# A change to a kernel

A Trainium2 kernel in raw Bass. Each change is traced through the code before it is run; then its result is given, and at the end why.

## The inputs

The reference program's inputs, by name, type and shape:

~~~text
L0_attn_x: float32 [4, 512, 256]
L0_attn_Wq_down: float32 [256, 48]
L0_attn_q_norm_w: float32 [48]
L0_attn_Wq_up: float32 [48, 2048]
L0_attn_Wq_rope: float32 [256, 1024]
L0_attn_Wkv_down: float32 [256, 64]
L0_attn_kv_norm_w: float32 [64]
L0_attn_Wk_up: float32 [64, 2048]
L0_attn_Wv_up: float32 [64, 2048]
L0_attn_Wk_rope: float32 [256, 1024]
L0_attn_Wout: float32 [2048, 256]
L0_ffn_gate_w: float32 [16, 256]
L0_ffn_W1: float32 [16, 176, 256]
L0_ffn_W2: float32 [16, 256, 176]
L0_ffn_W3: float32 [16, 176, 256]
L0_ffn_Ws1: float32 [352, 256]
L0_ffn_Ws2: float32 [256, 352]
L0_ffn_Ws3: float32 [352, 256]
L0_c: float32 [4, 256]
L0_wmod: float32 [256, 1536]
~~~

## The kernel

This version passes the check below. Parts that the changes do not touch are left out, as marked.

~~~python
from contextlib import ExitStack
import math
import numpy as np
import concourse.bass as bass
from concourse import mybir
F32 = mybir.dt.float32
F32R = mybir.dt.float32r
F16 = mybir.dt.float16
I32 = mybir.dt.int32
U32 = mybir.dt.uint32
ALU = mybir.AluOpType
ACT = mybir.ActivationFunctionType
AX_X = mybir.AxisListType.X
P = 128
NB, SEQ, D = 4, 512, 256
TB = SEQ // P
NT = NB * TB
KD = D // P
H, HD, RD = 16, 128, 64
QL, KL = 48, 64
GH = 4
NG = H // GH
EPS_RMS, EPS_LN = 1e-6, 1e-5
SCALE = (HD + RD) ** -0.5
E, TOPK, EG, TOPG = 16, 4, 4, 2
FI = 176
FC = FI // 2
ES = E + 2
SLOT_TILES = NT * P * TOPK // P + E
X_W = D
X_DEST = D + E
XW = D + 2 * E
NOWHERE = NT * P * TOPK
PARTS_AHEAD = 8
CYCLE = 4
PACK = CYCLE + 2
assert SLOT_TILES % CYCLE == 0 and E ** PACK <= 2 ** 24
R_EARLY, R_TRI = 0, EG * EG
R_FULL = R_TRI + P
R_TILE = R_FULL + NT
R_TOKEN = R_TILE + SLOT_TILES
R_ALL = R_TOKEN + NT
# ... lines 43 to 61 stand in the diff
        at[8 * p + 2].append(("kl", p + LEAD))
        at[8 * p + 5].append(("ot", p - 1))
    for g in range(PAIRS // 2):
# ... lines 65 to 71 stand in the diff
assert AUX_N % 2 == 0
ASIDE = 1
LOGIT_ORDER = [b for b in range(NB) if b != ASIDE] + [ASIDE]
PADS = SLOT_TILES // NB
assert PADS * NB == SLOT_TILES
def program(nc, x, cT, wmod, wdn, wqup, wkup, wvup, wout, wrope, trig, eye, qnw_bc, kvw, kvw2, wgate, w13, w2,
            route, out):
    ctx = ExitStack()
    with ctx:
        def sb(name, shape, dt=F32):
            return ctx.enter_context(nc.sbuf_tensor(name, shape, dt))
        def sem(name):
            return ctx.enter_context(nc.semaphore(name))
        bank = [ctx.enter_context(nc.psum_tensor(f"bank{i}", [P, 512], F32)) for i in range(8)]
        score_bank, max_bank, out_bank, aux_bank = bank[0:2], bank[2:4], bank[4:6], bank[6:8]
# ... lines 87 to 91 left out
        ident = sb("ident", [P, P])
# ... lines 93 to 102 left out
        def sb2(name, shape, dt=F32):
            return attention.enter_context(nc.sbuf_tensor(name, shape, dt))
        trig_s = sb2("trig_s", [P, 2, SEQ])
        wr_hi = sb2("wr_hi", [P, KD, PAIRS, 2 * P], F32R)
        wr_lo = sb2("wr_lo", [P, KD, PAIRS, 2 * P], F32R)
        ab_hi = sb2("ab_hi", [P, H * KL], F32R)
        ab_lo = sb2("ab_lo", [P, H * KL], F32R)
# ... lines 110 to 112 left out
        mout = sb2("mout", [P, 2, H // 2, D], F32R)
        modT = sb2("modT", [P, 2, KD, NB])
        lat = sb2("lat", [P, NT, P])
        vals = sb2("vals", [P, NT, 2, VW], F16)
        h_st = sb2("h_st", [P, 2, KD, SEQ], F32R)
        lat_st = sb2("lat_st", [P, 2, 2, SEQ], F32R)
        before_qk = ExitStack()
        qk_raw = before_qk.enter_context(nc.sbuf_tensor("qk_raw", [P, 2, RING // 2 * 4 * SEQ], F32))
        before_qk.close()
        qk = sb2("qk", [P, RING, 2, 2, SEQ], F32R)
        o_tok = sb2("o_tok", [P, 2, TB, 2 * KL])
        pad = sb2("pad", [P, XW])
        halves = qk_raw[:]
        wr_raw = halves[:, 0]
        wout_s = halves[:, 1].rearrange("p (h d) -> p h d", h=H)
# ... lines 128 to 131 left out
        wqup_s = sb1("wqup_s", [P, H, QL])
        wkup_s = sb1("wkup_s", [P, H, KL])
        ab_f = sb1("ab_f", [KL, H * QL])
# ... lines 135 to 150 left out
        csil_bc = sb1("csil_bc", [P, KD, NB, P])
        h_f = sb1("h_f", [P, KD, SEQ])
        gabs, gsgn = h_f[:, 0, :], h_f[:, 1, :]
        wvup_s = sb1("wvup_s", [P, H, KL])
        kvw2_s = sb1("kvw2_s", [P, 1])
        xn = halves[:, 1, 0:2 * TB * D].rearrange("p (a t d) -> p a t d", a=2, t=TB)
        dsq = mod_o[:].rearrange("p a w n -> p (a w n)")[:, 0:2 * TB * (QL + KL)].rearrange("p (t n) -> p t n", t=2 * TB)
        def h_slot(b):
            return h_st if b == 0 else h_hl
        def ab_used(ab):
            return ab[0:KL].rearrange("p (h c) -> p h c", h=H)[:, :, 0:QL]
        def lat_slot(b):
            return lat_st[:, 0] if b == 0 else lat_hl
        first.close()
# ... lines 165 to 171 stand in the diff
        p_lo = sb2("p_lo", [P, TB, SEQ], F16)
        oT = sb2("oT", [P, 2, 2, SEQ], F32R)
        y_gate = sb2("y_gate", [P, 2, 2, D])
        attention.close()
        w_hi = sb("w_hi", [P, ES, KD, 2 * FI], F32R)
        loaded = ExitStack()
        w_raw = loaded.enter_context(nc.sbuf_tensor("w_raw", [P, ES, KD, 2 * FI], F32))
        loaded.close()
        w_lo = sb("w_lo", [P, ES, KD, 2 * FI], F32R)
        w2_p = sb("w2_p", [P, ES, 2, D])
        w2_s = w2_p[0:FC]
        h2T = w2_p[:, 0:4].rearrange("p e c n -> p (e c n)").rearrange("p (a k t) -> p a k t", a=2, k=KD)
        own_i = sb("own_i", [P, SLOT_TILES], I32)
        gw_s = sb("gw_s", [P, KD, E])
# ... lines 186 to 234 left out
        ygate = h2_flat[:, 6 * D:8 * D].rearrange("p (j n) -> p j n", j=2)
        ld_a, ld_b, ld_c, ld_d, ld_m, ld_v = (sem(n) for n in ("ld_a", "ld_b", "ld_c", "ld_d", "ld_m", "ld_v"))
        ld_x = [sem(f"ld_x{b}") for b in range(NB)]
        dve_c, pool_c = sem("dve_c"), sem("pool_c")
        c_exp, c_sil, mod_mm, mod_ev = sem("c_exp"), sem("c_sil"), sem("mod_mm"), sem("mod_ev")
        ab_mm, ab_ev = sem("ab_mm"), sem("ab_ev")
        m_mm, m_ev, g_mm, g_ev = sem("m_mm"), sem("m_ev"), sem("g_mm"), sem("g_ev")
        wr_h, wr_l, ab_h, ab_l = sem("wr_h"), sem("wr_l"), sem("ab_h"), sem("ab_l")
        zeroed = sem("zeroed")
        p_stat, p_rstd, p_xn, p_tr, p_h, p_hhi, p_hlo = (sem(n) for n in
            ("p_stat", "p_rstd", "p_xn", "p_tr", "p_h", "p_hhi", "p_hlo"))
        p_dn, p_ssq, p_rms, p_ncq, p_ctr, p_chi, p_clo, p_st, p_cst = (sem(n) for n in
            ("p_dn", "p_ssq", "p_rms", "p_ncq", "p_ctr", "p_chi", "p_clo", "p_st", "p_cst"))
        p_dnev = sem("p_dnev")
# ... lines 249 to 257 stand in the diff
        s_turn, s_eo, s_hi, s_lo, s_kl, s_ot, s_yg, s_x = (sem(n) for n in
            ("s_turn", "s_eo", "s_hi", "s_lo", "s_kl", "s_ot", "s_yg", "s_x"))
        stored, mb_mm, mb_ev, ld_f = (sem(n) for n in
            ("stored", "mb_mm", "mb_ev", "ld_f"))
        ld_w2 = sem("ld_w2")
        padded, pad_set, sent, masked, counted, listed, indexed, extended = (sem(n) for n in
            ("padded", "pad_set", "sent", "masked", "counted", "listed", "indexed", "extended"))
        z_x, z_hi, z_lo, z_h, z_sl, z_g, z_gt, z_gTc, z_y, z_zg = (sem(n) for n in
            ("z_x", "z_hi", "z_lo", "z_h", "z_sl", "z_g", "z_gt", "z_gTc", "z_y", "z_zg"))
        e_go, f_centred, f_h2p = sem("e_go"), sem("f_centred"), sem("f_h2p")
        z_now = sem("z_now")
        e_mul, e_sel, e_idx, e_yc = (sem(n) for n in ("e_mul", "e_sel", "e_idx", "e_yc"))
        ld_s = [sem(f"ld_s{j}") for j in range(CYCLE)]
        e_put = [sem(f"e_put{j}") for j in range(CYCLE)]
        ld_y = [sem(f"ld_y{j}") for j in range(PARTS_AHEAD)]
        y_half, y_sum, y_gat, y_add = sem("y_half"), sem("y_sum"), sem("y_gat"), sem("y_add")
        mb_st = [sem("mb_st0"), sem("mb_st1")]
        mb_ld = [sem("mb_ld0"), sem("mb_ld1")]
        ld_ws, ld_ws2, ld_w = sem("ld_ws"), sem("ld_ws2"), sem("ld_w")
        w_h, w_l, f_stat, f_rstd, f_h2, f_tr, f_h2T, f_lg, f_sg = (sem(n) for n in
            ("w_h", "w_l", "f_stat", "f_rstd", "f_h2", "f_tr", "f_h2T", "f_lg", "f_sg"))
        e_x, e_hi, e_lo, e_h, e_sl, e_g, e_gt, e_gTc, e_y = (sem(n) for n in
            ("e_x", "e_hi", "e_lo", "e_h", "e_sl", "e_g", "e_gt", "e_gTc", "e_y"))
        block = ctx.enter_context(nc.Block())
        def aux_count(i, k):
            return k + 1 if i is None else AUX_N * i + len(AUX_FIRST) + k + 1
# ... lines 284 to 291 stand in the diff
                return s_kl, pair_count(i, t[1]) + 1
            if t[0] == "ot":
                return s_ol, pair_count(i, t[1]) + 3
# ... lines 295 to 300 stand in the diff
            return 16 * FILLS * ((r // 2 if i is None else (PAIRS // 2) * i + r // 2) + 1)
        def of_rows(x):
            return slice(0, P) if x else slice(RD, P)
        def op_count(i, g, n):
            return PAIRS * i + 2 * (g + 1) + n
        def aux_tasks():
            k = 0
            for u in range(UNITS):
                for t in AUX_AT[u]:
                    yield u, k, t
                    k += 1
        AUX_K = {t: k for u, k, t in aux_tasks()}
        def prep_batch(i, r):
            return i if r < PAIRS else (i + 1) % NB
# ... lines 315 to 326 left out
        def expert_steps(engine, step, look_up=None):
            def ahead(first):
                return () if look_up is None else (look_up(first),)
# ... lines 330 to 349 left out
        def _(sp):
            sp.dma_start(cT_s[:], cT).then_inc(ld_a, 16)
            sp.dma_start(wmod_s[:, :, 0:2 * D], wmod[:, :, 0:2 * D]).then_inc(ld_a, 16)
            sp.dma_start(ident[:], eye).then_inc(ld_a, 16)
# ... lines 354 to 361 left out
            half_w = KD * PAIRS * 2 * P // 2
# ... lines 363 to 378 left out
                sp.dma_start(h_st[:].bitcast(F32).rearrange("p a k t -> p (a k t)"),
                             h_dram[bass.ds(b, 1)].rearrange("b p n -> (b p) n")).then_inc(staged_h, 16)
            def stage_latents(b, par):
                sp.dma_start(lat_st[:].bitcast(F32).rearrange("p z a t -> p z (a t)")[:, bass.ds(par, 1), :],
                             lat_dram[bass.ds(b, 1)].rearrange("b p n -> p b n")).then_inc(staged_l, 16)
            def fill(i, r):
                done, z = filled[r % 2], r % 2
                for w in range(2):
                    sp.wait_ge(s_eo, 2 * pair_count(i, r) + w + 1)
                    for x in range(2):
                        for h in range(2):
                            sp.dma_start(rows_f[RD + 32 * w:RD + 32 * (w + 1), z, x, h],
                                         turns[32 * (2 * x + h):32 * (2 * x + h + 1), 0, w]).then_inc(done, 16)
                    if w == 0:
# ... lines 393 to 398 stand in the diff
                if i is None:
                    sp.wait_ge(*((m_mm, 4) if s >= 2 else (wr_l, 1)))
                else:
# ... lines 402 to 407 stand in the diff
                sp.dma_start(lat_dram[b], lat_slot(b).bitcast(F32).rearrange("p a t -> p (a t)"))\
                    .then_inc(p_st0 if b == 0 else p_cst, 16)
            def store_modulations(b):
                sp.wait_ge(mb_ev, b + 1)
                sp.dma_start(mod_dram[b], mod_o[:, b % 2].rearrange("p a n -> p (a n)")).then_inc(mb_st[b % 2], 16)
            store_latents(1)
            store_latents(0)
            for b in range(2):
                store_modulations(b)
                store_latents(2 + b)
            store_modulations(2)
            fill_latents(None, 0)
            fill_latents(None, 1)
            fill(None, 0)
            store_modulations(3)
            store_inputs(0)
            fill(None, 1)
# ... lines 425 to 430 stand in the diff
            for q in mb_st:
                sp.wait_ge(q, 32)
            sp.wait_ge(pad_set, 3)
            with sp.Fori(0, NB) as i:
                for q in q_lat:
# ... lines 436 to 453 stand in the diff
            sp.wait_ge(staged_h, 16 * NB)
            sp.wait_ge(staged_l, 16 * NB)
            for q in q_lat:
                sp.wait_ge(q, 16 * (NB + 1))
            for z in range(2):
                sp.wait_ge(filled[z], fills(NB, LEAD - 1 - (LEAD - 1 - z) % 2))
            sp.wait_ge(s_x, PAIRS * NB + 4)
            for b in range(NB):
                if b >= 2:
                    sp.wait_ge(*modulated(b - 2))
                sp.dma_start(modb[:, b % 2].rearrange("p a n -> p (a n)"), mod_dram[b]).then_inc(mb_ld[b % 2], 16)
                if b == 0:
                    sp.wait_ge(padded, 16 * NB)
                    sp.dma_start(gw_s[:], wgate).then_inc(ld_f, 16)
# ... lines 468 to 503 left out
        def _(pe):
            def mm3(dst, l_hi, l_lo, r_hi, r_lo, start, stop):
                pe.matmul(dst, l_hi, r_hi, start=start, stop=False)
                pe.matmul(dst, l_hi, r_lo, start=False, stop=False)
                return pe.matmul(dst, l_lo, r_hi, start=False, stop=stop)
            pe.wait_ge(ld_a, 48)
            pe.wait_ge(c_sil, 1)
            for w in range(2):
                for c in range(KD):
                    for k in range(KD):
                        mm = pe.matmul(aux_bank[0][:, (w * KD + c) * NB:(w * KD + c + 1) * NB],
                                       wmod_s[:, k, w * D + c * P:w * D + (c + 1) * P],
                                       csil[:, k, :], start=(k == 0), stop=(k == KD - 1))
            mm.then_inc(mod_mm, 1)
            def down(b):
# ... lines 519 to 521 left out
                for t in range(TB):
                    for k in range(KD):
                        mm = pe.matmul(out_bank[b % 2][:, t * P:t * P + QL + KL], h_f[:, k, t * P:(t + 1) * P],
                                       wdn_s[:, k, :], start=(k == 0), stop=(k == KD - 1))
                mm.then_inc(p_dn, 1)
            def turn_latents(b):
# ... lines 528 to 530 left out
                for t in range(TB):
                    mm = pe.transpose(max_bank[b % 2][:, t * P:(t + 1) * P], lat[:, b * TB + t, :], ident[:])
                mm.then_inc(p_ctr, 1)
            pe.wait_ge(mod_ev, 1)
            for b in range(NB):
                pe.wait_ge(p_xn, b + 1)
                for k in range(KD):
                    if b > 0:
                        pe.wait_ge(p_h, KD * (b - 1) + k + 1)
                    for t in range(TB):
                        mm = pe.transpose(aux_bank[k][:, t * P:(t + 1) * P], xn[:, b % 2, t, k * P:(k + 1) * P], ident[:])
                    mm.then_inc(p_tr, 1)
# ... lines 543 to 549 left out
            for h in range(H):
                mm = pe.matmul(out_bank[h // 8][0:KL, (h % 8) * QL:(h % 8 + 1) * QL], wkup_s[:, h, :],
                               wqup_s[:, h, :], start=True, stop=True)
                if h % 8 == 7:
                    mm.then_inc(ab_mm, 1)
            def row_modulations(b):
                for z, chunks in enumerate(((2, 5), (3, 4))):
                    if b > 0:
                        pe.wait_ge(mb_ev if z else g_ev, b)
                    for w in range(2):
                        for k in range(KD):
                            mm = pe.matmul(score_bank[z][:, w * D:(w + 1) * D], csil_bc[:, k, b, :],
                                           wmod_s[:, k, chunks[w] * D:(chunks[w] + 1) * D],
                                           start=(k == 0), stop=(k == KD - 1))
                    mm.then_inc(mb_mm if z else g_mm, 1)
            def aux(i, k, t):
                dst = aux_home(i, k)
                if i is None and k >= 2:
                    pe.wait_ge(*read_out(None, AUX_FIRST[k - 2]))
# ... lines 569 to 576 stand in the diff
                        pe.wait_ge(staged_h, 16 * (i + 1))
                    g = r % PAIRS
                    of = slice(w * P, (w + 1) * P)
                    for c in range(KD):
                        mm = mm3(dst[:], wr_hi[:, c, g, of], wr_lo[:, c, g, of],
                                 h_st[:, 0, c, :], h_st[:, 1, c, :], c == 0, c == KD - 1)
                elif t[0] == "kl":
                    r = t[1]
                    if i is not None and r == PAIRS:
                        pe.wait_ge(staged_l, 16 * (i + 1))
                    g = r % PAIRS
                    par = 0 if i is None else prep_batch(i, r) % 2
# ... lines 589 to 600 stand in the diff
                    for q in range(TB):
                        mm = pe.transpose(dst[:, q * P:(q + 1) * P], o_tok[:, p % 2, q, :], ident[:])
                else:
                    _, g, n = t
                    if n == 0:
                        pe.wait_ge(s_ol, pair_count(i, 2 * g + 1) + 3)
                    g2 = 2 * g % PAIRS
                    for q in range(2):
                        for pp in range(2):
                            tok = slice((2 * n + q) * P, (2 * n + q + 1) * P)
                            mm = mm3(dst[:, q * D:(q + 1) * D], oT[:, pp, 0, tok], oT[:, pp, 1, tok],
                                     mout[:, 0, g2 + pp, :],
                                     mout[:, 1, g2 + pp, :], pp == 0, pp == 1)
                mm.then_inc(aux_done, 1)
            def score_max(i, k):
                s, q = k // TB, k % TB
                if q == 0:
                    pe.wait_ge(s_hi, 2 * (head_count(i, s) + 1))
                    if s % H < RING:
                        pe.wait_ge(q_lat[s % RING], 16 * ((0 if i is None else i) + s // H + 1))
                if i is not None:
# ... lines 622 to 634 stand in the diff
                    pe.wait_ge(s_exp, w - 1)
                tok = slice(c * P, (c + 1) * P)
                mm3(score_bank[w % 2][:], qk[:, s % RING, 1, 0, tok], qk[:, s % RING, 1, 1, tok],
                    qk[:, s % RING, 0, 0, :], qk[:, s % RING, 0, 1, :], True, True).then_inc(s_score, 1)
            def weigh_values(i, u):
                s, c = u // TB, u % TB
                pe.wait_ge(s_pl, UNITS * i + u + 1)
                if c == 0:
                    pe.wait_ge(s_norm, H * i + s + 1)
                for q in range(TB):
                    tok = slice(q * P, (q + 1) * P)
                    for n, (p, a) in enumerate(((p_hi, 0), (p_lo, 0), (p_hi, 1))):
                        mm = pe.matmul(out_bank[s % 2][:, q * VW:(q + 1) * VW], p[:, c, tok],
                                       vals[:, bass.ds(i * TB + c, 1), a, :].rearrange("p t n -> p (t n)"),
                                       start=(c == 0 and q == 0 and n == 0), stop=(c == TB - 1 and q == TB - 1 and n == 2),
                                       skip_group_check=True)
                mm.then_inc(s_pv, 1)
            pe.wait_ge(ab_ev, 2)
            pe.wait_ge(p_clo, 1)
            pe.wait_ge(ld_m, 16)
            pe.wait_ge(c_sil, 2)
            pe.wait_ge(wr_l, 1)
            pe.wait_ge(wr_h, 1)
# ... lines 658 to 664 stand in the diff
                if k < 2:
                    turn_latents(2 + k)
            pe.wait_ge(ld_v, 48)
            for q in range(4):
                if q >= 2:
                    pe.wait_ge(m_ev, q - 1)
                for pr in range(2 * q, 2 * q + 2):
                    for s in range(2):
                        mm = pe.matmul(out_bank[q % 2][s * KL:(s + 1) * KL, (pr % 2) * D:(pr % 2 + 1) * D],
                                       wvup_s[:, 2 * pr + s, :], wout_s[:, 2 * pr + s, :], start=True, stop=True)
                mm.then_inc(m_mm, 1)
# ... lines 676 to 685 stand in the diff
            pe.wait_ge(s_kl, LEAD)
            pe.wait_ge(spared, 4)
            pe.wait_ge(v_l, 1)
            with pe.Fori(0, NB) as i:
# ... lines 690 to 702 stand in the diff
            pe.wait_ge(ld_f, 32)
            def turn_inputs(n):
                pe.wait_ge(*modulated(LOGIT_ORDER[n]))
                if n >= 2:
                    pe.wait_ge(f_h2T, n - 1)
                for k in range(KD):
                    for t in range(TB):
                        mm = pe.transpose(bank[(0, 3)[n % 2] + k][:, t * P:(t + 1) * P],
                                          h2[:, LOGIT_ORDER[n] * TB + t, k * P:(k + 1) * P], ident[:])
                mm.then_inc(f_tr, 1)
            def logits(n):
                pe.wait_ge(f_h2T, n + 1)
                if n >= 2:
                    pe.wait_ge(f_sg, n - 1)
                for t in range(TB):
                    at = (LOGIT_ORDER[n] * TB + t) * E
                    for k in range(KD):
                        mm = pe.matmul(bank[(2, 5)[n % 2]][:, at:at + E], h2T[:, n % 2, k, t * P:(t + 1) * P],
                                       gw_s[:, k, :], start=(k == 0), stop=(k == KD - 1))
                mm.then_inc(f_lg, 1)
# ... lines 723 to 728 left out
            def inner_products(par, h_par, w_hi_e, w_lo_e):
                for k in range(KD):
                    tok = slice(k * P, (k + 1) * P)
                    mm = mm3(h_bank[h_par][:, 0:2 * FI], x_hl[:, par, 0, tok], x_hl[:, par, 1, tok],
                             w_hi_e(k), w_lo_e(k), k == 0, k == KD - 1)
                return mm
            def turn_gated(par):
                for c in range(2):
                    mm = pe.transpose(g_bank[par][0:FC, c * P:(c + 1) * P], g_s[:, par, c * FC:(c + 1) * FC], ident[:])
                return mm
            def shared_position(t, par):
# ... lines 740 to 755 left out
                def outer(c):
# ... lines 757 to 761 left out
                    for h in range(2):
                        mm = pe.matmul(y_bank[par][:, 0:D], gT[:, c, h, :], w2_s[:, E + c, h, :],
                                       start=(c == 0 and h == 0), stop=(c == 1 and h == 1))
                    if c == 1:
                        mm.then_inc(z_y, 1)
                if within(t + 2, NT):
# ... lines 768 to 770 left out
                    for k in range(KD):
                        mm = pe.transpose(x_bank[par][:, k * P:(k + 1) * P], x_now[:, k * P:(k + 1) * P], ident[:])
                    mm.then_inc(z_x, 1)
# ... lines 774 to 805 left out
            def expert_position(n, j, experts):
# ... lines 807 to 810 left out
                if within(n + 3, SLOT_TILES):
# ... lines 812 to 817 left out
                    for k in range(KD):
                        mm = pe.transpose(x_bank[jm % 2][:, k * P:(k + 1) * P], xs[:, jm, k * P:(k + 1) * P], ident[:])
                    mm.then_inc(e_x, 1)
# ... lines 821 to 838 left out
                if within(n, SLOT_TILES):
# ... lines 840 to 845 left out
                    for h in range(2):
                        mm = pe.matmul(y_bank[j % 2][:, 0:D], gT[:, j % 2, h, :],
                                       w2_s[:, bass.ds(expert, 1), h, :].rearrange("p a n -> p (a n)"),
                                       start=(h == 0), stop=(h == 1))
                    mm.then_inc(e_y, 1)
            expert_steps(pe, expert_position, expert_numbers)
        @block.vector
        def _(dve):
# ... lines 854 to 906 left out
            def split_latents(b):
# ... lines 908 to 910 left out
                dve.tensor_tensor(lat_slot(b)[:, 1, :], max_bank[b % 2][:], lat_slot(b)[:, 0, :].bitcast(F32),
# ... lines 912 to 947 left out
            dve.tensor_tensor(ab_used(ab_lo), ab_f[:].rearrange("p (h c) -> p h c", h=H), ab_used(ab_hi).bitcast(F32), ALU.subtract)\
# ... lines 949 to 976 left out
            dve.memset(o_tok[:, 1], 0.0).then_inc(s_norm, 1)
            dve.memset(vals[:, :, 0, KL:], V_UP)
            dve.memset(idle[:, 2:3], 0.0).then_inc(s_ol, 1)
            dve.memset(vals[:, :, 1, KL:], 0.0).then_inc(s_norm, 1)
            def turn(i, k, t):
                _, w, r = t
                src = aux_home(i, k)
                if w == 0 and (i is not None or r > 0):
                    dve.wait_ge(filled[(r - 1) % 2], fills(i, r - 1))
                dve.wait_ge(aux_done, aux_count(i, k))
                dve.tensor_tensor(turns[:, w, w], src[:], trig_s[:, 0], ALU.mult)
                dve.tensor_tensor(turns[:, w, 1 - w], src[:], trig_s[:, 1], ALU.mult).then_inc(s_turn, 1)
            def low_rows(i, s, x):
                rows = of_rows(x)
                dve.wait_ge(s_hi, 2 * head_count(i, s) + 2 - x)
                dve.tensor_tensor(qk[rows, s % RING, x, 1, :], rows_f[rows, (s // 2) % 2, x, s % 2, :],
                                  qk[rows, s % RING, x, 0, :].bitcast(F32), ALU.subtract).then_inc(s_lo, 1)
            def low_outputs(i, k, p):
                dve.wait_ge(s_ot, pair_count(i, p) + 2)
                dve.tensor_tensor(oT[:, p % 2, 1, :], aux_home(i, k)[:], oT[:, p % 2, 0, :].bitcast(F32), ALU.subtract)\
                    .then_inc(s_ol, 1)
            def gated(i, k, t):
                _, g, n = t
                dve.wait_ge(aux_done, aux_count(i, k))
                dve.wait_ge(s_x, op_count(i, g, n) + 1)
                dve.tensor_tensor(y_gate[:, n], aux_home(i, k)[:].rearrange("p (q n) -> p q n", q=2),
                                  gate[:, bass.ds(out_slot(i, g), 1), 0, :].to_broadcast([P, 2, D]),
                                  ALU.mult).then_inc(s_yg, 1)
            def row_max(i, k):
                q = k % TB
                dve.wait_ge(s_mm, (0 if i is None else UNITS * i) + k + 1)
                dve.tensor_reduce(nmax[:, k % MAXES:k % MAXES + 1], max_bank[q % 2][:], AX_X, ALU.max, negate=True)\
                    .then_inc(s_max, 1)
            def normalise(i, s):
                dve.wait_ge(s_pv, UNITS * i + TB * (s + 1))
                of_head = out_bank[s % 2][:, 0:TB * VW].rearrange("p (q c) -> p q c", q=TB)
                dve.reciprocal(rinv[:, s % 2, :].unsqueeze(2), of_head[:, :, KL:KL + 1]).then_inc(s_rinv, 1)
                dve.wait_ge(s_rinv, H * i + s + 1)
                hh = s % 2
                dve.tensor_tensor(o_tok[:, (s // 2) % 2, :, hh * KL:(hh + 1) * KL], of_head[:, :, 0:KL],
                                  rinv[:, s % 2, :].unsqueeze(2).to_broadcast([P, TB, KL]), ALU.mult).then_inc(s_norm, 1)
            dve.wait_ge(p_hhi, NB)
            dve.wait_ge(p_hlo, NB)
            turn(None, 0, AUX_FIRST[0])
            row_modulations(0)
            split_latents(2)
            turn(None, 1, AUX_FIRST[1])
# ... lines 1024 to 1026 left out
            turn(None, 3, AUX_FIRST[3])
            row_modulations(3)
            turn(None, 4, AUX_FIRST[4])
            for s in range(2):
                low_rows(None, s, 1)
                low_rows(None, s, 0)
            turn(None, 6, AUX_FIRST[6])
            turn(None, 7, AUX_FIRST[7])
            for q in mb_st:
                dve.wait_ge(q, 32)
            value_weights()
            low_rows(None, 2, 1)
            low_rows(None, 2, 0)
            for k in range(MAX_AHEAD):
                row_max(None, k)
            dve.tensor_scalar(vals[:, :, 0, 0:KL], lat[:, :, 0:KL], V_UP, None, ALU.mult).then_inc(v_h, 1)
            dve.wait_ge(v_h, 1)
            dve.scalar_tensor_tensor(out=vals[:, :, 1, 0:KL], in0=lat[:, :, 0:KL], scalar=V_UP, in1=vals[:, :, 0, 0:KL],
                                     op0=ALU.mult, op1=ALU.subtract).then_inc(v_l, 1)
# ... lines 1046 to 1053 stand in the diff
                        if t[0] == "op":
                            gated(i, AUX_K[t], t)
                    if u % 8 == 6:
                        low_outputs(i, AUX_K[("ot", u // 8 - 1)], u // 8 - 1)
                    if u % TB == TB - 1:
                        normalise(i, u // TB)
            def second_statistics(first_b, last_b):
                for t in range(first_b * TB, last_b * TB):
                    ins = dve.bn_stats(bst2[:, t, :], xa[:, TB + t, :])
                chain(ins)
                for t in range(first_b * TB, last_b * TB):
                    ins = dve.bn_aggr(mv2[:, t, :], bst2[:, t, :])
                ins.then_inc(f_stat, 1)
            dve.wait_ge(s_x, PAIRS * NB + 2)
# ... lines 1068 to 1071 left out
            dve.wait_ge(s_x, PAIRS * NB + 4)
            dve.wait_ge(s_norm, H * NB + 2)
            second_statistics(NB - 1, NB)
            for z in range(2):
                dve.wait_ge(filled[z], fills(NB, LEAD - 1 - (LEAD - 1 - z) % 2))
# ... lines 1077 to 1117 left out
            while step < E:
                dst = pre[:, n % 2]
                dve.tensor_copy(dst[:, :, 0:step], src[:, :, 0:step])
                chain(dve.tensor_tensor(dst[:, :, step:], src[:, :, step:], src[:, :, 0:E - step], ALU.add))
                src, n, step = dst, n + 1, 2 * step
# ... lines 1123 to 1133 left out
            while step < E:
                dst = pre[:, n % 2]
                dve.tensor_copy(dst[:, :, 0:step], src[:, :, 0:step])
                chain(dve.tensor_tensor(dst[:, :, step:], src[:, :, step:], src[:, :, 0:E - step], ALU.add))
                src, n, step = dst, n + 1, 2 * step
# ... lines 1139 to 1148 left out
            while step < NT:
                dst = pre[:, n % 2]
                dve.tensor_copy(dst[:, 0:step, :], src[:, 0:step, :])
                chain(dve.tensor_tensor(dst[:, step:, :], src[:, step:, :], src[:, 0:NT - step, :], ALU.add))
                src, n, step = dst, n + 1, 2 * step
# ... lines 1154 to 1187 left out
            for d in range(PACK - 2, -1, -1):
                dst = packed_f[:, d % 2, :]
                chain(dve.scalar_tensor_tensor(out=dst, in0=src, scalar=float(E), in1=own_f[:, d:d + digits],
                                               op0=ALU.mult, op1=ALU.add))
                src = dst
# ... lines 1193 to 1279 left out
        def _(act):
            act.wait_ge(ld_a, 48)
            act.activation(cexp[:], cT_s[:], ACT.Exp, scale=-1.0).then_inc(c_exp, 1)
            def split_latents(b):
                act.wait_ge(p_ctr, b + 1)
                if b > 1:
                    act.wait_ge(p_cst, 16 * (b - 1))
                act.activation(lat_slot(b)[:, 0], max_bank[b % 2][:], ACT.Copy).then_inc(p_chi, 1)
            for b in range(NB):
                act.wait_ge(p_h, KD * (b + 1))
                if b > 1:
                    act.wait_ge(p_st, 16 * (b - 1))
                act.activation(h_slot(b)[:, 0], h_f[:], ACT.Copy).then_inc(p_hhi, 1)
            act.wait_ge(zeroed, 2)
            split_latents(0)
            act.wait_ge(ld_b, 48)
            act.activation(wr_hi[:].rearrange("p k g n -> p (k g n)"), wr_raw, ACT.Copy).then_inc(wr_h, 1)
            act.wait_ge(ab_ev, 2)
            act.activation(ab_used(ab_hi), ab_f[:].rearrange("p (h c) -> p h c", h=H), ACT.Copy).then_inc(ab_h, 1)
            act.wait_ge(p_st, 16 * (NB - 1))
# ... lines 1300 to 1308 stand in the diff
                act.wait_ge(aux_done, aux_count(i, k))
                act.activation(kl_f[:], aux_home(i, k)[:], ACT.Copy).then_inc(s_kl, 1)
            def high_rows(i, s, x):
                rows = of_rows(x)
                if x:
                    act.wait_ge(filled[(s // 2) % 2], fills(i, s // 2))
                    if i is not None:
                        act.wait_ge(s_score, UNITS * i + TB * (s - RING + 1) + 1)
                act.activation(qk[rows, s % RING, x, 0, :], rows_f[rows, (s // 2) % 2, x, s % 2, :], ACT.Copy).then_inc(s_hi, 1)
            def high_outputs(i, k, p):
                act.wait_ge(aux_done, aux_count(i, k))
                act.activation(oT[:, p % 2, 0, :], aux_home(i, k)[:], ACT.Copy).then_inc(s_ot, 1)
            def exponentials(i, u):
                act.wait_ge(s_score, (0 if i is None else UNITS * i) + u + 1)
                act.activation(p_hi[:, u % TB, :], score_bank[u % 2][:], ACT.Exp, bias=log_up[:, 0:1], scale=SCALE)
                if i is not None:
                    act.wait_ge(s_pl, UNITS * i + u - 1)
                elif u >= 2:
                    act.wait_ge(s_pl, u - 1)
                act.activation(p_f[:, u % 2, :], score_bank[u % 2][:], ACT.Exp, bias=log_up[:, 0:1], scale=SCALE)\
                    .then_inc(s_exp, 1)
            act.wait_ge(p_cst, 16 * (NB - 1))
            key_latents(None, 2, 0)
            key_latents(None, 5, 1)
            act.wait_ge(spared, 1)
            for s in range(2):
                high_rows(None, s, 1)
                high_rows(None, s, 0)
            key_latents(None, 8, 2)
            for q in mb_st:
                act.wait_ge(q, 32)
            for q in range(4):
                act.wait_ge(m_mm, q + 1)
                act.activation(mout[:, 0, 2 * q:2 * q + 2, :], out_bank[q % 2][:].rearrange("p (a n) -> p a n", a=2),
                               ACT.Copy, scale=kvw2_s[:, 0:1]).then_inc(m_h, 1)
# ... lines 1344 to 1360 stand in the diff
                    if u % 8 == 5:
                        high_outputs(i, AUX_K[("ot", u // 8 - 1)], u // 8 - 1)
            high_outputs(NB, 0, -1)
            def gate_exponentials(n):
                b = LOGIT_ORDER[n]
                act.wait_ge(f_lg, n + 1)
                act.activation(sg[:, b * TB:(b + 1) * TB, :], bank[(2, 5)[n % 2]][:, b * TB * E:(b + 1) * TB * E]
                               .rearrange("p (t e) -> p t e", t=TB), ACT.Exp, scale=-1.0).then_inc(f_sg, 1)
            for n in range(NB):
                act.wait_ge(f_tr, n + 1)
                if n >= 2:
                    act.wait_ge(f_lg, n - 1)
                for k in range(KD):
                    ins = act.activation(h2T[:, n % 2, k, :], bank[(0, 3)[n % 2] + k][:], ACT.Copy)
# ... lines 1375 to 1379 left out
            act.activation(w_hi[:, E:], w_raw[:, E:], ACT.Copy).then_inc(w_h, 1)
# ... lines 1381 to 1383 left out
            def fetch(t):
                act.activation(x_now[:], h2[:, bass.ds(t, 1), 0:D].rearrange("p a n -> p (a n)"), ACT.Copy).then_inc(z_now, 1)
            fetch(0)
            def shared_position(t, par):
                if within(t + 2, NT):
# ... lines 1389 to 1391 left out
                    act.activation(x_hl[:, par, 0, :], x_bank[par][:, 0:D], ACT.Copy).then_inc(z_hi, 1)
# ... lines 1393 to 1400 left out
                if within(t, NT):
                    if static(t) and t == 0:
                        act.wait_ge(ld_w, 64)
                    act.activation(w_hi[:, bass.ds(t, 1)].rearrange("p a k n -> p (a k n)"),
                                   w_raw[:, bass.ds(t, 1)].rearrange("p a k n -> p (a k n)"), ACT.Copy).then_inc(w_h, 1)
            shared_steps(act, shared_position)
            def expert_position(n, j):
                if within(n + 3, SLOT_TILES):
# ... lines 1409 to 1414 left out
                    act.activation(x_hl[:, par, 0, :], x_bank[par][:, 0:D], ACT.Copy).then_inc(e_hi, 1)
# ... lines 1416 to 1423 left out
                if within(n, SLOT_TILES):
# ... lines 1425 to 1427 left out
                    act.activation(ys[:, j], y_bank[j % 2][:, 0:D], ACT.Copy).then_inc(e_yc, 1)
            expert_steps(act, expert_position)
        @block.gpsimd
        def _(pool):
# ... lines 1432 to 1483 left out
            def spare_rows(z):
                pool.memset(qk[0:SPARE, 2 * z:2 * z + 2, 0].bitcast(F32), 0.0).then_inc(spared, 1)
            def key_rows():
                pool.memset(rows_f[0:SPARE, :, 1], 0.0).then_inc(spare_c, 1)
                pool.wait_ge(spare_c, 1)
                pool.memset(rows_f[0:1, :, 1], 1.0).then_inc(spared, 1)
            def low_probs(i, u):
                pool.wait_ge(s_exp, (0 if i is None else UNITS * i) + u + 1)
# ... lines 1492 to 1503 left out
            pool.memset(oT[:, 0].bitcast(F32), 0.0).then_inc(spared, 1)
            for u in range(AHEAD):
                low_probs(None, u)
            with pool.Fori(0, NB) as i:
                for u in range(UNITS):
                    low_probs(i, u + AHEAD)
                    if u % 8 == 2:
                        rotate(i, u // 8 + LEAD)
                    for t in AUX_AT[u]:
# ... lines 1513 to 1564 left out
def lay_out(inputs):
# ... lines 1566 to 1568 left out
    def heads(w, r):
        return w.reshape(r, H, HD).transpose(2, 1, 0)
    def rotary(w):
        return w.reshape(D, PAIRS, 2, RD // 2, 2).transpose(0, 1, 4, 2, 3)
    r = np.stack([rotary(a["L0_attn_Wq_rope"]), rotary(a["L0_attn_Wk_rope"])], axis=3).reshape(D, PAIRS * 2 * P)
    out = {
# ... lines 1575 to 1581 left out
        "wout": a["L0_attn_Wout"].reshape(H, HD, D).transpose(1, 0, 2),
# ... lines 1583 to 1598 left out
def kernel(**inputs):
# ... lines 1600 to 1603 left out
    args = {n: nc.dram_tensor(f"in_{n}", a.shape, mybir.dt.from_np(a.dtype), kind="ExternalInput").ap()
            for n, a in arrays.items()}
    args["out"] = nc.dram_tensor("out_x", (NT * P, D), F32, kind="ExternalOutput").ap()
# ... lines 1607 to 1609 left out
~~~

## The check

Each version is built for the chip and then run in the instruction-level simulator with its race detector on. The run must end, and the outputs must be finite and agree with the reference within bounds. A version can fail by a data race, a semaphore race, a deadlock, NaN or inf, wrong values, a read of memory that it has not written, or a refusal by the build. The simulator fills memory that was never written with NaN and refuses most reads of bytes that still belong to an earlier tile. The race detector takes semaphore waits and drains, with what follows from them, as order. Queue order serves between TensorE's matmuls and transposes, except in the row-tile case below; on another engine it does not order a compute instruction's write after an earlier compute instruction's read, whatever the distance. It also counts as data races, when nothing orders them, two engines on one PSUM bank and 32-partition quadrant, reads included; two matmuls from different row tiles of one tiling mode into one bank and quadrant; and two Pool instructions in which different Q7 cores both read or both write the same 16 partitions, the cores being counted from each operand's start partition. A wait on an engine's compute instruction covers its earlier compute instructions. Most reads of SBUF or PSUM bytes last written under another tensor's name are refused, padding included.

## Change 1, to the kernel above

~~~diff
--- before.py
+++ after.py
@@ -43,19 +43,17 @@
 UNITS = H * TB
 PAIRS = H // 2
 AHEAD = 3
-MAX_AHEAD = 2 * TB
+MAX_AHEAD = 2 * TB + 1
 SPARE = P - RD - QL
 LATENTS = KL + QL
 VW = KL + 2
-MAXES = 2 * TB
+MAXES = 4 * TB
 RING = 4
 FILLS = 10
 LEAD = 3
 P_UP, V_UP = 1024.0, 1024.0
 def aux_plan():
     at = {u: [] for u in range(UNITS)}
-    for s in range(H):
-        at[TB * s].append(("sh", s + 1))
     for p in range(PAIRS):
         at[8 * p].append(("pr", 0, p + LEAD))
         at[8 * p + 1].append(("pr", 1, p + LEAD))
@@ -65,7 +63,7 @@
         for n in range(2):
             at[16 * g + 7 + n].append(("op", g - 1, n))
     return at
-AUX_FIRST = [t for r in range(LEAD) for t in (("pr", 0, r), ("pr", 1, r), ("kl", r))] + [("sh", 0)]
+AUX_FIRST = [t for r in range(LEAD) for t in (("pr", 0, r), ("pr", 1, r), ("kl", r))]
 AUX_AT = aux_plan()
 AUX_LIST = [t for u in range(UNITS) for t in AUX_AT[u]]
 AUX_N = len(AUX_LIST)
@@ -165,7 +163,7 @@
         turns = sb2("turns", [P, 2, 2, SEQ])
         rows_f = sb2("rows_f", [P, 2, 2, 2, SEQ])
         kl_f = sb2("kl_f", [P, SEQ])
-        nmax = sb2("nmax", [P, MAXES])
+        nmax = sb2("nmax", [P, MAXES], F32R)
         rinv = sb2("rinv", [P, 2, TB])
         p_f = sb2("p_f", [P, 2, SEQ])
         p_hi = sb2("p_hi", [P, TB, SEQ], F16)
@@ -249,9 +247,10 @@
         staged_h, staged_l, p_st0 = sem("staged_h"), sem("staged_l"), sem("p_st0")
         filled = [sem("filled0"), sem("filled1")]
         q_lat = [sem(f"q_lat{j}") for j in range(RING)]
-        s_score, s_max, s_exp, s_mm, s_sh, s_pv, s_norm, s_rinv = (sem(n) for n in
-            ("s_score", "s_max", "s_exp", "s_mm", "s_sh", "s_pv", "s_norm", "s_rinv"))
+        s_score, s_max, s_exp, s_mm, s_pv, s_norm, s_rinv = (sem(n) for n in
+            ("s_score", "s_max", "s_exp", "s_mm", "s_pv", "s_norm", "s_rinv"))
         s_pl, v_h, v_l, log_set = (sem(n) for n in ("s_pl", "v_h", "v_l", "log_set"))
+        s_sh = [sem("s_sh0"), sem("s_sh1")]
         spared, spare_c = sem("spared"), sem("spare_c")
         aux_done = sem("aux_done")
         s_ol, m_h = sem("s_ol"), sem("m_h")
@@ -284,8 +283,6 @@
         def aux_home(i, k):
             return aux_bank[(k if i is None else len(AUX_FIRST) + k) % 2]
         def read_out(i, t):
-            if t[0] == "sh":
-                return s_sh, head_count(i, t[1]) + 1
             if t[0] == "pr":
                 return s_turn, 2 * pair_count(i, t[2]) + t[1] + 1
             if t[0] == "kl":
@@ -295,6 +292,8 @@
             return s_yg, op_count(i, t[1], t[2]) + 1
         def head_count(i, s):
             return s if i is None else H * i + s
+        def shifts(i, s):
+            return 16 * ((s // 2 if i is None else PAIRS * i + s // 2) + 1)
         def pair_count(i, r):
             return r if i is None else PAIRS * i + r
         def fills(i, r):
@@ -393,6 +392,10 @@
                         sp.wait_ge(s_kl, pair_count(i, r) + 1)
                         for h in range(2):
                             sp.dma_start(rows_f[SPARE:RD, z, 1, h], kl_f[h * KL:h * KL + QL]).then_inc(done, 16)
+            def prepare(i, p):
+                shift_row(i, 2 * p + 2)
+                fill(i, p + LEAD)
+                shift_row(i, 2 * p + 3)
             def fill_latents(i, s):
                 par = 0 if i is None else (i + 1) % 2
                 latents = lat_st[KL:LATENTS].bitcast(F32).rearrange("p z a t -> p z (a t)")[:, bass.ds(par, 1), :]
@@ -402,6 +405,11 @@
                     sp.wait_ge(s_score, UNITS * i + TB * (s - RING + 1))
                 sp.dma_start(qk[SPARE:RD, s % RING, 0].bitcast(F32).rearrange("p a t -> p (a t)").unsqueeze(1), latents)\
                     .then_inc(q_lat[s % RING], 16)
+            def shift_row(i, s):
+                sp.wait_ge(s_max, (0 if i is None else UNITS * i) + TB * (s + 1))
+                at = TB * s % MAXES
+                sp.dma_start(qk[0:1, s % RING, 0, 1, :].bitcast(F32),
+                             nmax[:, at:at + TB].bitcast(F32)).then_inc(s_sh[s % 2], 16)
             def store_latents(b):
                 sp.wait_ge(p_chi, b + 1)
                 sp.wait_ge(p_clo, b + 1)
@@ -425,6 +433,8 @@
             fill_latents(None, 2)
             fill_latents(None, 3)
             fill(None, 2)
+            shift_row(None, 0)
+            shift_row(None, 1)
             sp.wait_ge(p_st, 16 * (NB - 1))
             sp.wait_ge(p_cst, 16 * (NB - 1))
             sp.wait_ge(p_st0, 32)
@@ -436,18 +446,20 @@
                     sp.wait_ge(q, 16 * (i + 1))
                 sp.wait_ge(aux_done, aux_count(i, 0))
                 stage_latents((i + 1) % NB, (i + 1) % 2)
-                for r in range(LEAD, PAIRS - 1):
-                    fill(i, r)
+                for p in range(4):
+                    prepare(i, p)
+                shift_row(i, 10)
                 sp.wait_ge(aux_done, aux_count(i, AUX_K[("pr", 1, PAIRS - 1)]))
                 stage_inputs((i + 1) % NB)
                 fill(i, PAIRS - 1)
-                fill(i, PAIRS)
+                shift_row(i, 11)
+                prepare(i, 5)
                 sp.wait_ge(staged_l, 16 * (i + 1))
                 fill_latents(i, H)
-                fill(i, PAIRS + 1)
+                prepare(i, 6)
                 fill_latents(i, H + 1)
                 fill_latents(i, H + 2)
-                fill(i, PAIRS + 2)
+                prepare(i, 7)
                 fill_latents(i, H + 3)
                 sp.dma_start(slots[bass.ds(i * (PADS * P), PADS * P)].rearrange("(s p) n -> p s n", p=P),
                              pad[:].unsqueeze(1).to_broadcast([P, PADS, XW])).then_inc(padded, 16)
@@ -569,8 +581,8 @@
                 elif i is not None and k >= 2:
                     pe.wait_ge(*read_out(i, (LAST if isinstance(i, int) else AUX_LIST)[k - 2]))
                 elif i is not None:
-                    kind, s = AUX_LIST[AUX_N - 2 + k]
-                    pe.wait_ge(*read_out(i, (kind, s - (H if kind == "sh" else PAIRS))))
+                    kind, r = AUX_LIST[AUX_N - 2 + k]
+                    pe.wait_ge(*read_out(i, (kind, r - PAIRS)))
                 if t[0] == "pr":
                     _, w, r = t
                     if i is not None and r == PAIRS and w == 0:
@@ -589,12 +601,6 @@
                     mm = mm3(dst[:], ab_hi[:, g * P:(g + 1) * P], ab_lo[:, g * P:(g + 1) * P],
                              lat_st[:, bass.ds(par, 1), 0, :].rearrange("p a n -> p (a n)"),
                              lat_st[:, bass.ds(par, 1), 1, :].rearrange("p a n -> p (a n)"), True, True)
-                elif t[0] == "sh":
-                    s = t[1]
-                    pe.wait_ge(s_max, (0 if i is None else UNITS * i) + TB * (s + 1))
-                    for q in range(TB):
-                        at = (TB * s + q) % MAXES
-                        mm = pe.transpose(dst[0:1, q * P:(q + 1) * P], nmax[:, at:at + 1], ident[:])
                 elif t[0] == "ot":
                     p = t[1]
                     pe.wait_ge(s_norm, H * i + 2 * p + 4)
@@ -622,13 +628,13 @@
                     pe.wait_ge(s_max, UNITS * i + k - 1)
                 elif k >= 2:
                     pe.wait_ge(s_max, k - 1)
-                pe.matmul(max_bank[q % 2][:], qk[:, s % RING, 0, 0, q * P:(q + 1) * P], qk[:, s % RING, 1, 0, :],
+                pe.matmul(max_bank[q % 2][:], qk[:, s % RING, 0, 0, :].rearrange("k (p t) -> k t p", t=TB)[:, q, :], qk[:, s % RING, 1, 0, :],
                           start=True, stop=True).then_inc(s_mm, 1)
             def score(i, w):
                 s, c = w // TB, w % TB
                 if c == 0:
                     pe.wait_ge(s_lo, 2 * (head_count(i, s) + 1))
-                    pe.wait_ge(s_sh, head_count(i, s) + 1)
+                    pe.wait_ge(s_sh[s % 2], shifts(i, s))
                 if i is not None:
                     pe.wait_ge(s_exp, UNITS * i + w - 1)
                 elif w >= 2:
@@ -658,7 +664,7 @@
             pe.wait_ge(ab_h, 1)
             pe.wait_ge(ab_l, 1)
             pe.wait_ge(zeroed, 2)
-            for k, t in enumerate(AUX_FIRST[:-1]):
+            for k, t in enumerate(AUX_FIRST):
                 aux(None, k, t)
                 if k < NB:
                     row_modulations(k)
@@ -676,10 +682,9 @@
             pe.wait_ge(p_clo, NB)
             pe.wait_ge(g_ev, NB)
             pe.wait_ge(mb_ev, NB)
-            pe.wait_ge(spared, 2)
+            pe.wait_ge(spared, 3)
             for k in range(MAX_AHEAD):
                 score_max(None, k)
-            aux(None, len(AUX_FIRST) - 1, AUX_FIRST[-1])
             for w in range(AHEAD):
                 score(None, w)
             pe.wait_ge(m_ev, 4)
@@ -690,13 +695,9 @@
                 for u in range(UNITS):
                     weigh_values(i, u)
                     score_max(i, u + MAX_AHEAD)
-                    for t in AUX_AT[u]:
-                        if t[0] == "sh":
-                            aux(i, AUX_K[t], t)
                     score(i, u + AHEAD)
                     for t in AUX_AT[u]:
-                        if t[0] != "sh":
-                            aux(i, AUX_K[t], t)
+                        aux(i, AUX_K[t], t)
             for k, t in enumerate(LAST):
                 aux(NB, k, t)
             pe.wait_ge(s_x, PAIRS * NB + 4)
@@ -1046,8 +1047,8 @@
             with dve.Fori(0, NB) as i:
                 for u in range(UNITS):
                     row_max(i, u + MAX_AHEAD)
-                    if u % TB in (1, 2):
-                        low_rows(i, u // TB + LEAD, 2 - u % TB)
+                    if u % TB in (0, 1):
+                        low_rows(i, u // TB + LEAD, 1 - u % TB)
                     for t in (AUX_AT[u - 1] if u > 0 else ()):
                         if t[0] == "pr":
                             turn(i, AUX_K[t], t)
@@ -1300,9 +1301,6 @@
             split_latents(1)
             split_latents(2)
             split_latents(3)
-            def shift_row(i, k, s):
-                act.wait_ge(aux_done, aux_count(i, k))
-                act.activation(qk[0:1, s % RING, 0, 1, :], aux_home(i, k)[0:1, :], ACT.Copy).then_inc(s_sh, 1)
             def key_latents(i, k, r):
                 if i is not None or r > 0:
                     act.wait_ge(filled[(r - 1) % 2], fills(i, r - 1))
@@ -1344,17 +1342,14 @@
             act.wait_ge(spared, 2)
             high_rows(None, 2, 1)
             high_rows(None, 2, 0)
-            shift_row(None, len(AUX_FIRST) - 1, 0)
             act.wait_ge(log_set, 1)
             for u in range(AHEAD):
                 exponentials(None, u)
             with act.Fori(0, NB) as i:
                 for u in range(UNITS):
-                    if u % TB == 0:
-                        shift_row(i, AUX_K[("sh", u // TB + 1)], u // TB + 1)
                     exponentials(i, u + AHEAD)
-                    if u % TB in (1, 2):
-                        high_rows(i, u // TB + LEAD, 2 - u % TB)
+                    if u % TB in (0, 1):
+                        high_rows(i, u // TB + LEAD, 1 - u % TB)
                     if u % 8 == 3:
                         r = u // 8 + LEAD
                         key_latents(i, AUX_K[("kl", r)], r)
~~~

### Trace

1. Hunks in diff order.
- Constants: `MAX_AHEAD` 8 to 9, `MAXES` 8 to 16; "sh" tasks leave `aux_plan` and `AUX_FIRST`.
- `nmax` becomes [128,16] F32R.
- `s_sh` becomes two DMA semaphores, with `shifts`.
- `read_out` loses "sh".
- SP gains `prepare` and `shift_row`, a DMA from `nmax` to `qk[0:1, s%4, 0, 1, :]`. The prologue and loop call them.
- PE: two-tuple unpacking for k<2, "sh" branch gone, stationary operand of `score_max` strided by 4, `score` waits on `s_sh[s % 2]`, `spared` wait 2 to 3, calls regrouped.
- DVE and ACT: low and high rows move one unit earlier. ACT loses `shift_row`.

2. Aux counts. `AUX_FIRST` has 9 entries. `AUX_LIST` holds 16 pr, 8 kl, 8 ot and 8 op = 40, so the assert on evenness holds. Bank is (9+k)%2 in the loop: k=0 uses bank 1, k=39 bank 0, and the next trip's k=0 uses bank 1, last used by k=38. The last two entries are ("kl",10) at u=58 and ("ot",6) at u=61, both two-tuples. k=1 waits `s_ol` 8(i-1)+6+3 = 8i+1, which `read_out` with r=-2 also gives.

3. First trip, k=0: is bank 1 free? Its previous user is `AUX_FIRST[7]`, read by DVE `turn(None, 7, ...)`, while the printed wait is on `s_kl` 3, an ACT count. DVE issues that turn before its `row_max` calls, and PE has already waited on `s_max` in `score_max`. A wait covers the engine's earlier instructions, so the read is ordered. For k=1, bank 0 was read by the third `key_latents`, and `pe.wait_ge(s_kl, LEAD)` covers it.

4. Token order. The DMA reads `nmax[p, at+t]` in order p, t and fills position 4p+t. `rearrange("k (p t) -> k t p", t=TB)[:, q, :]` gives output row p the token 4p+q, and `row_max` puts that block in column at+q. The layouts agree. For s=17, at = 68%16 = 4; each group of four stays inside 16 columns. Source and destination both hold 512 elements although they are [128,4] and [1,512]; whether the builder insists on equal shapes is not printed, so it stays a small doubt. Both bitcasts are four-byte, and neither side is PSUM.

5. Is row 0 initialised before the DMA? `spare_rows` clears it. PE waits `spared` 3 before `score_max`; the first shift needs `s_max` 4, which follows through `s_mm` and DVE. The order in which Pool issues these memsets is left out. The earlier memset is behind the shift as far as the three counts go. Score index 8 of the maxima reaches slot 2: it waits `s_hi` 6 and `q_lat[2]` 16, and ACT's `high_rows(None, 2, ...)` precedes its exponentials, so this does not block.

6. Can shift s overwrite a row that head s-4 still needs? The shift needs maximum 4s+3, issued by PE at u=4s-6. By then scores through 4s-4 are issued, and head s-4 ends at score 4s-13. PE completion is in program order by the Trainium skill (TensorE: Matmul & The Clock Gate), and the chain PE, DVE, SP closes it.

7. Reuse of `nmax`. `row_max` 4s+16 runs at u=4s+7. PE has then passed score 4s, which waited on shift s. The DMA's read is finished before the column is rewritten.

8. Can shift s+2 fill the count for shift s? The skill's DMA page warns that two DMAs in flight on one semaphore blur the count. Shift s+2 needs maximum 4s+11, issued at u=4s+2, after score 4s was issued behind its wait. Values: s=0 gives 16, s=2 gives 32, s=16 in trip i gives 16(8i+9), equal to `shifts(i+1, 0)`. No overlap on a parity.

9. SP queue for deadlock. `row_max(i,u+9)` brings `s_max` to 64i+u+10. Shift 2 needs 12: u=2. Shift 3 needs 16: u=6. Fill p+3 follows shift 2p+2 (u=8p+2) and is first demanded by DVE at u=8p+9. Middle: shift 10 needs 44 (u=34), and shift 11 needs 48 (u=38). End: `fill_latents(i, 16)` needs `s_score` 52 and is demanded by maximum 64 at u=55; slot 17 follows shift 15 (u=54) and is demanded at u=59. Slot 18 needs score count 60 and is demanded at u=63. Shift 17 needs 72 and DVE reaches 73. No cycle.

10. Moved rows. `high_rows` of head s ends at u=4s-11; maximum 4s is issued at u=4s-9. Its key write waits `s_score` 4(s-3)+1, past all reads of head s-4. `low_rows` for head 2r-3 finishes at u=8r-23, before the turn that leads to fill r, so `rows_f` is free when refilled.

11. What collects the shifts issued last? In trip i=3, `prepare(i, 7)` issues shifts 16 and 17. The final PE score is u=63, w=66, head 16; its wait at w=64 covers shift 16 on `s_sh[0]`. Head 17 would start at w=68, which is never issued. The final target of `s_sh[1]` is `shifts(3, 17)` = 16*(24+8+1) = 528, but its highest wait is for head 15, 512.

12. Could another wait cover shift 17? After the loop SP waits `staged_h`, `staged_l`, every `q_lat`, both `filled` and `s_x`; none counts this DMA. Its issue after `s_max` 264 orders its start only. Fill 10 is an earlier DMA and `fill_latents(i, H + 3)` a later one; by the skill's DMA page, two DMAs through the same engine are not ordered, and one's semaphore says nothing of another's landing.

13. Does later code touch those bytes? `attention.close()` releases `qk`, then `w_hi`, `w_lo` and `w2_p` are allocated. Offsets from the start of the attention region: `w_hi` 0 to 50688, `w_lo` to 101376, `w2_p` to 138240. The printed attention tensors before `qk` sum to 4096+32768+8192+16384+64+8192+4224+8192+8192 = 90304. Slot 1, query low starts 8192+2048 further, at 100544, and ends at 102592. Lines 110 to 112 are left out and may shift this up, but about 35 KiB would be needed to leave `w2_p`. Partition 0 is inside both weight tensors, and both get filled for the expert phase. That weight write meets the DMA's unordered write to `qk`.

14. Weighing: steps 2 to 10 close, apart from the DMA shape doubt. The surest fault is step 11: the last `shift_row(i, 17)` has no wait on its completion, and its `qk` bytes are reused by the weights. The run itself need not give wrong numbers, but the race detector should report two unordered writes. The forecast is a data race at the passage from attention to experts.

Verdict before the run: it fails with a data race (chance of passing: 13 in 100).

### Result

The version passed the check. It also gave the right result on a Trainium2 chip.

## Why change 1 passed

A near version failed with a data race:

~~~text
RaceCondition: Single-core race (core 0)
WRITE(nmax) without proper synchronization with prior op READ(nmax) that updates s_sh0 to 16, but this WRITE only waited on s_sh0 >= 0. The prior op is SDMA packets on HWDGE queue of SP (qSPDynamicHW) engines 0,1,2,3,4,5,6,7,8,9,10,11,12,13,14,15 (#65 on engine 0).
Prior Instruction I-151 :  SP DMACopy wait:S[s_max]>=4 out=[dt.float32@qk_set+512:[[8192, 1], [4, 128], [1, 4]]] in=[dt.float32@nmax_set:[[8, 128], [1, 1], [1, 4]]] queue=qSPDynamicHW mode=Copy oob_is_err=True cce_op=AluOpType.bypass single_packet=False ant_dge_precooked=False  update:S[s_sh0]+=16
[cut]
~~~

From that version to this one:

~~~diff
--- before.py
+++ after.py
@@ -48,5 +48,5 @@
 LATENTS = KL + QL
 VW = KL + 2
-MAXES = 2 * TB
+MAXES = 4 * TB
 RING = 4
 FILLS = 10
~~~

The easiest place to break is the reuse of `nmax`, now read by a DMA on SP. DVE's `row_max` has no wait on `s_sh`; PE's wait in `score`, passed on through `s_mm`, protects a column.

With `MAXES = 4 * TB`, maximum 4s+16 rewrites the first column of head s. It is issued at u=4s+7, while `score` 4s waited on `s_sh[s % 2]` at u=4s-3, or before the loop for s=0.

With `MAXES = 2 * TB`, `row_max(None, 8)` rewrites column 0 in the prologue. PE issues all nine `score_max` calls before `score(None, 0)`, the first wait on `s_sh0`. The message shows this: the DMA waited `s_max` >= 4 and read four columns of eight, and the write "only waited on s_sh0 >= 0".

The last shift, 17, is never waited on by name. Likely cover: `fill_latents(i, H + 3)` follows it on SP, moves 48 partitions and so uses 16 engines. The skill's DMA page says each increment lands only after every earlier write from that SDMA engine. `sp.wait_ge(q, 16 * (NB + 1))` takes its full count before SP issues the expert phase's loads. The chip gave the right result.

The trace in hindsight. Step 12 went wrong. It says of the `q_lat` waits that "none counts this DMA", and takes from "two DMAs through the same engine are not ordered" that a later semaphore tells nothing.

The same page says the semaphore increment is a strongly ordered write, landing after all earlier writes of its SDMA engine. Its warning about a later DMA's semaphore concerns a later DMA on fewer engines. The engine counts were never formed: 128 for the shift's outer dimension and 48 for `qk[SPARE:RD, ...]` both give 16. `q_lat[3]` receives one fill before the loop and four within it, so 80 covers the fill after shift 17.

Steps 11 and 13 count correctly (528 against 512; bytes 100544 to 102592), but show only a missing named wait and shared bytes. Step 14 inherits the error. Step 7 had closed the real risk correctly. The shape doubt of step 4 did not materialise.

To carry over. When a DMA has no wait of its own, check whether a later awaited DMA on the same queue uses every SDMA engine the first one used, since its strongly ordered increments then cover the earlier writes. When a DMA becomes the reader of a rotating buffer, count the prologue's rewrites against the first wait on that DMA.
